# A change to a kernel

A Trainium2 kernel in raw Bass. Each change is traced through the code before it is run; then its result is given, and at the end why.

## The inputs

The reference program's inputs, by name, type and shape:

~~~text
L0_attn_x: float32 [4, 512, 128]
L0_attn_w_qkv: float32 [384, 128]
L0_attn_b_qkv: float32 [384]
L0_attn_w_out: float32 [128, 128]
L0_attn_b_out: float32 [128]
L0_ffn_Wg: float32 [128, 8]
L0_ffn_W1: float32 [8, 128, 256]
L0_ffn_b1: float32 [8, 256]
L0_ffn_W2: float32 [8, 256, 128]
L0_ffn_b2: float32 [8, 128]
L0_c: float32 [4, 128]
L0_wmod: float32 [128, 768]
L1_attn_Wq: float32 [128, 128]
L1_attn_Wk: float32 [128, 128]
L1_attn_Wv: float32 [128, 128]
L1_attn_Wo: float32 [128, 128]
L1_attn_bo: float32 [128]
L1_attn_betas: float32 [1, 4, 1, 1]
L1_attn_mem: float32 [4, 32, 32]
L1_attn_z: float32 [4, 32, 1]
L1_ffn_Wqkv: float32 [6, 128, 3072]
L1_ffn_q_scale: float32 [6, 64]
L1_ffn_k_scale: float32 [6, 64]
L1_ffn_Wo: float32 [6, 1024, 128]
L1_ffn_ln_g: float32 [6, 128]
L1_ffn_ln_b: float32 [6, 128]
L1_ffn_W1: float32 [6, 128, 682]
L1_ffn_b1: float32 [6, 682]
L1_ffn_W2: float32 [6, 341, 128]
L1_ffn_b2: float32 [6, 128]
L1_c: float32 [4, 128]
L1_wmod: float32 [128, 768]
~~~

## The kernel

This version passes the check below. Parts that the changes do not touch are left out, as marked.

~~~python
import math
from contextlib import ExitStack
import numpy as np
import concourse.bass as bass
from concourse import mybir
F32 = mybir.dt.float32
F32R = mybir.dt.float32r
BF16 = mybir.dt.bfloat16
ALU = mybir.AluOpType
ACT = mybir.ActivationFunctionType
AX = mybir.AxisListType
P = 128
B = 4
S = 512
T = S // P
# ... lines 16 to 20 left out
DEPTH, HL, DL, WIN = 6, 16, 64, 32
# ... lines 22 to 64 left out
    def __init__(self, eng, sem, base=0):
        self.eng, self.sem, self.base, self.n = eng, sem, base, 0
# ... lines 67 to 80 left out
def build(nc, ins, out):
    ctx = ExitStack()
    with ctx:
        def sb(name, shape, dt=F32):
            return ctx.enter_context(nc.sbuf_tensor(name, shape, dt))
        def here():
            return (nc.sbuf_base + 31) // 32 * 32
        def sem(name):
            return ctx.enter_context(nc.semaphore(name))
# ... lines 90 to 133 left out
        YT = sb("YT", [P, B * S])
# ... lines 135 to 155 left out
        class Area:
            def __init__(self):
                self.at = 0
            def take(self, *shape, part=P):
                n = int(np.prod(shape))
                v = arena[0:part, self.at:self.at + n]
# ... lines 162 to 212 left out
        def H(b):
            return YT[:, b * S:(b + 1) * S]
        def rows(b):
            return YT[:, b * S:(b + 1) * S].rearrange("p (t k) -> p t k", k=P)
        a = Area()
        xsF, hB = xcur[:, 0, :], hT[:, 0, :]
# ... lines 219 to 232 left out
        ri = a.take(HL)
        PT = a.take(PAIRS, P)
        oT = a.take(PAIRS, 2 * P)
        ge = a.take(FFC, S)
        w1_hi = nc.alloc_sbuf_tensor_at("w1_hi", [P, 2 * DI], F32R, offset=arena_at + 4 * a.at)
        a.take(2 * DI)
        fa = a.take(FFC, S)
        oT_last = Vt[:, 0:2, :].rearrange("p t n -> p (t n)").rearrange("p (a q) -> p a q", q=2 * P)
        V2 = slab[:, 0:G * INNER].rearrange("p (b w f) -> p b w f", b=2, w=G)
        On = slab[:, G * INNER:(G + 1) * INNER]
        fin = rb.rearrange("p k n -> p (k n)").rearrange("p (b s) -> p b s", b=B)
        fout = ra.rearrange("p r k n -> p (r k n)")[:, 0:B * S].rearrange("p (b s) -> p b s", b=B)
        pj = ctx.enter_context(nc.psum_tensor("pj", [P, 2, S], F32))
        tr = ctx.enter_context(nc.psum_tensor("tr", [P, 2, S], F32))
        sc = ctx.enter_context(nc.psum_tensor("sc", [P, 2, S], F32))
        oo = ctx.enter_context(nc.psum_tensor("oo", [P, 2, S], F32))
        STACK = [pj[:, 0], pj[:, 1], tr[:, 0], tr[:, 1]]
        SBANK = [pj[:, 0], pj[:, 1], sc[:, 0]]
        TBANK = [tr[:, 0], tr[:, 1], sc[:, 1]]
        AUX = oo[:, 1]
        ld_const = sem("ld_const")
        ld_late = sem("ld_late")
        ld_x = [sem(f"ld_x{b}") for b in range(B)]
        ld_mid = sem("ld_mid")
        ld_q, ld_k, ld_v, ld_wo, ld_ff = sem("ld_q"), sem("ld_k"), sem("ld_v"), sem("ld_wo"), sem("ld_ff")
        st_out = sem("st_out")
        dve_c, pool_c = sem("dve_c"), sem("pool_c")
        zeroed = sem("zeroed")
        set_tr = sem("set_tr")
        set_ev = sem("set_ev")
        silu_e, silu_d = sem("silu_e"), sem("silu_d")
        x_tr, x_in = sem("x_tr"), sem("x_in")
        mod_ok = sem("mod_ok")
        ln_in, ln_var, ln_rstd, ln_norm, ln_back, ln_out = (
            sem("ln_in"), sem("ln_var"), sem("ln_rstd"), sem("ln_norm"), sem("ln_back"), sem("ln_out"))
        qk_mm, qk_ev, v_mm, v_ev = sem("qk_mm"), sem("qk_ev"), sem("v_mm"), sem("v_ev")
        q_masked = sem("q_masked")
        st_mm, st_hi, st_lo = sem("st_mm"), sem("st_hi"), sem("st_lo")
        scores, biased, probs, p_tr, pe_dve, pe_act, pv_done = (
            sem("scores"), sem("biased"), sem("probs"), sem("p_tr"), sem("pe_dve"), sem("pe_act"),
            sem("pv_done"))
        o_copied, o_tr, o_tok = sem("o_copied"), sem("o_tr"), sem("o_tok")
        of_tr, of_ev, prj, x_add = sem("of_tr"), sem("of_ev"), sem("prj"), sem("x_add")
        elu_m, elu_e, elu_s, mem_mm, mixed = (
            sem("elu_m"), sem("elu_e"), sem("elu_s"), sem("mem_mm"), sem("mixed"))
        am_ok = sem("am_ok")
        lg_mm, lg_sub, lg_exp, routed, s_tr, s_ev = (
            sem("lg_mm"), sem("lg_sub"), sem("lg_exp"), sem("routed"), sem("s_tr"), sem("s_ev"))
        m_h, m_relu, m_bc, m_sc, m_y = (
            sem("m_h"), sem("m_relu"), sem("m_bc"), sem("m_sc"), sem("m_y"))
        gate_out = sem("gate_out")
        gate_in = [sem(f"gate_in{n}") for n in range(NE)]
        y_in = sem("y_in")
        xs_h, xs_m, xs_l, tabs = sem("xs_h"), sem("xs_m"), sem("xs_l"), sem("tabs")
        wh_ok, wl_ok = (sem("wq_h"), sem("wk_h"), sem("wv_h")), (sem("wq_l"), sem("wk_l"), sem("wv_l"))
        pj_mm, sq_ev, rot_ev, ss_ok, qk_rdy, v_cp = (
            sem("pj_mm"), sem("sq_ev"), sem("rot_ev"), sem("ss_ok"), sem("qk_rdy"), sem("v_cp"))
        qk_tr, qk_cp, sc_mm, t_sub, e_exp, ri_ok = (
            sem("qk_tr"), sem("qk_cp"), sem("sc_mm"), sem("t_sub"), sem("e_exp"), sem("ri_ok"))
        e_tr, on_ok, on_tr = sem("e_tr"), sem("on_ok"), sem("on_tr")
# ... lines 293 to 298 stand in the diff
            sem("w1_mm"), sem("gelu_ev"), sem("ff_ev"), sem("w2_mm"), sem("y_ff"))
        lnb_in, lnb_var, lnb_rstd, lnb_norm, lnb_back, lnb_out = (
            sem("lnb_in"), sem("lnb_var"), sem("lnb_rstd"), sem("lnb_norm"), sem("lnb_back"), sem("lnb_out"))
        masked, tab_ok = sem("masked"), sem("tab_ok")
        x_fin, f_tr, f_cp = sem("x_fin"), sem("f_tr"), sem("f_cp")
        ln_bn, ln_ag, lnb_bn, lnb_ag = sem("ln_bn"), sem("ln_ag"), sem("lnb_bn"), sem("lnb_ag")
        mx_ok, sm_ok, r_ok, sum_ok = sem("mx_ok"), sem("sm_ok"), sem("r_ok"), sem("sum_ok")
        pow_ok, log_ok, newt = sem("pow_ok"), sem("log_ok"), sem("newt")
        LNA = (ln_in, ln_var, ln_rstd, ln_norm, ln_back, ln_out, ln_bn, ln_ag)
        LNB = (lnb_in, lnb_var, lnb_rstd, lnb_norm, lnb_back, lnb_out, lnb_bn, lnb_ag)
        NORMS = [("A", 0), ("A", 1), ("A", 2), ("B", 0), ("A", 3), ("B", 1), ("B", 2), ("B", 3),
                 ("C", 0), ("C", 1), ("C", 2), ("C", 3), ("D", 0), ("D", 1), ("D", 2), ("D", 3)]
        NORM_AT = {n_: i for i, n_ in enumerate(NORMS)}
        ENTERED = {n_: i for i, n_ in enumerate(n_ for n_ in NORMS if n_[0] != "A")}
        NORM_BANKS = {n_: (sc[:, 1], oo[:, 1]) for n_ in NORMS}
        for b_ in range(B):
            NORM_BANKS["A", b_] = (None, AUX)
            NORM_BANKS["D", b_] = (oo[:, 0], oo[:, 1])
        for b_ in range(B - 1):
            NORM_BANKS["B", b_] = (AUX, AUX)
        NORM_BANKS["D", 0] = (AUX, AUX)
        NORM_BANKS["C", 3] = (oo[:, 0], oo[:, 1])
        LN_COLS = {"A": (CA, SA), "B": (CB, SB), "C": (6 + CA, 6 + SA), "D": (6 + CB, 6 + SB)}
        LD_W = (ld_q, ld_k, ld_v)
        LNB_BANKS = (sc[:, 1], oo[:, 0])
        def wait(eng, s_, v_):
            if v_ > 0:
                eng.wait_ge(s_, v_)
        block = ctx.enter_context(nc.Block())
        N_CONST = []
        NB = DEPTH * B
        NTILE = NB * T
        def LC(m, k, w=P):
            return lcol[0:w, m // B, k:k + 1]
        class Slot:
            def __init__(self, l, b, t):
                self.l, self.b, self.t = l, b, t
                self.n = l * B + b
                self.g = self.n * T + t
                first, last = l == 0, l == DEPTH
                self.later = 0 < l < DEPTH
                self.new = not last
                self.c_ = t < 1 and b == 0 if last else not (first and b == 0 and t < 1)
                self.d_ = t < 2 and b == 0 if last else not (first and b == 0 and t < 2)
                self.m1 = None if (first and b < 1) or (last and b > 0) else self.n - 1
                self.m2 = None if first and b < 2 else self.n - 2
                self.l1 = l if b >= 1 else l - 1
                self.l2 = l if b >= 2 else l - 1
                self.mw, self.iw = (self.n, 0) if t == 3 else (self.m1, t + 1)
                self.lw = l if t == 3 or b >= 1 else l - 1
                self.yw = (b if t == 3 else (b - 1) % B) * S + self.iw * P
                self.y0, self.y1, self.y2 = ((b - k) % B * S for k in range(3))
                self.ahead = None if last or (b == B - 1 and l == DEPTH - 1) else (b + 1) % B * S
        def run_slots(slot):
            for l in range(DEPTH):
                for b in range(B):
                    for t in range(T):
                        slot(Slot(l, b, t))
        TA, TZ, MY, MZ = NTILE - 2, NTILE - 1, NB - 2, NB - 1
        def gated(m, k):
            return m + 1 if m < MY else MY + (m - MY) * FFC + k + 1
        LAST_FF = {MY: (pj, sc, pj), MZ: (pj, sc, tr)}
        LAST_DOWN = {MY: oo[:, 1], MZ: oo[:, 0]}
        LAST_NORM = (tr[:, 0], tr[:, 1])
        LAST_TURN = (oo[:, 0], oo[:, 1], oo[:, 1], pj[:, 0])
        @block.sync
        def _(sp):
# ... lines 366 to 421 left out
            def wo_weights(l):
                wait(sp, wo_mm, l * (T * B))
# ... lines 424 to 448 left out
            def slot(s_):
# ... lines 450 to 452 left out
                layer_end = s_.ahead is not None and b == B - 1 and t == T - 1
# ... lines 454 to 500 left out
        def _(pe):
# ... lines 502 to 545 left out
            def stack_banks(k, b, lo, hi):
                for i in range(lo, hi):
# ... lines 548 to 572 left out
            def group_out(k, g):
                gb = places(k)[3]
                pe.wait_ge(o_copied, gb + g + 1)
                for t in range(T):
                    last = tp(oo[:, 0, t * P:(t + 1) * P], OTs[:, t * P:(t + 1) * P])
# ... lines 578 to 588 left out
            def weigh(k, g, i, lo, hi):
                nh = places(k)[0]
                for j in range(lo, hi):
                    for r in range(4):
                        h, q = 4 * g + r, slice(32 * r, 32 * r + 32)
                        last = mm(oo[q, 0, i * P:(i + 1) * P], VH[(h // nh + k) % 2][:, j, h % nh, :],
# ... lines 595 to 640 left out
            def first_layer(h):
# ... lines 642 to 644 left out
                if b < B - 1:
# ... lines 646 to 657 left out
                    for f, i in enumerate(FILL.get(r, ())):
# ... lines 659 to 662 left out
                        stack(0, b + 1, i, oo[:, 0] if f else AUX)
                    if r == 12:
                        pe.wait_ge(o_tok, h // 4 - 1)
                        value_rows(0, b + 1, oo[:, 0])
# ... lines 667 to 704 left out
            def down(j):
                b, n = divmod(j, NE)
                if n == 0:
# ... lines 708 to 712 left out
                    mm(oo[:, 0], mb2[:, :], sT[0:NE, :], stop=False)
                pe.wait_ge(m_sc, j + 1)
                for c in range(2):
                    last = mm(oo[:, 0], mw2[:, n, c, :], hsc[:, j % 2, c, :], start=False,
                              stop=(n == NE - 1 and c == 1))
                last.then_inc(m_y, 1)
            def beside(b, n):
# ... lines 720 to 735 left out
                if b >= 2:
# ... lines 737 to 739 left out
                    if n == 3:
                        memory(b - 2, (sc[:, 1], oo[:, 1]))
# ... lines 742 to 773 left out
            def second_layer():
# ... lines 775 to 797 left out
                out_turn(1, 1, oo[:, 0])
# ... lines 799 to 802 left out
                out_project(1, 1, oo[:, 0])
# ... lines 804 to 827 left out
                for u in range(2):
                    mm(sc[:, u], ident[:, :], YT[:, 0:S])
# ... lines 830 to 902 left out
            def values(n, g, t, i):
# ... lines 904 to 907 left out
                for pr in range(4 * i, 4 * i + 4):
                    for u in range(2):
                        d = slice(u * DL, (u + 1) * DL)
                        for w in range(G):
                            q = slice(w * WIN, (w + 1) * WIN)
                            last = mm(oo[q, u, pr * DL:(pr + 1) * DL], PT[d, pr, q],
# ... lines 914 to 925 left out
            def slot(s_):
                l, b, t, n, g = s_.l, s_.b, s_.t, s_.n, s_.g
                new, c_, d_, m1, m2 = s_.new, s_.c_, s_.d_, s_.m1, s_.m2
# ... lines 929 to 938 left out
                        pe.wait_ge(qk_cp, g * 4)
                    turn_both(g, t, 0)
                def turn_k():
                    if d_:
                        pe.wait_ge(pt_cp, (g - 1) * 2)
                    else:
                        pe.wait_ge(qk_cp, (g - 1) * 4 + 2)
                    turn_both(g - 1, t - 1, 1)
                def probs():
                    pe.wait_ge(e_exp, g - 1)
                    for j in range(2):
                        if c_:
                            pe.wait_ge(qk_cp, (g - 1) * 4 + j + 1)
                        else:
                            pe.wait_ge(o_cp, (g - 3) * 2 + j + 1)
                        turn_probs(g - 2, j)
                def values_(i):
                    if i == 0 and s_.mw is not None:
                        pe.wait_ge(y_att, s_.mw * T + s_.iw + 1)
                    if i == 0 and t == 0 and m2 is not None:
                        pe.wait_ge(lnb_out, m2 + 1)
                    if i == 0 and 1 <= t < 3 and m2 is not None:
                        pe.wait_ge(up_cp, m2 * 4 + 2 * t)
                    if i == 0 and t == 3 and m2 is not None:
                        pe.wait_ge(ff_ev, gated(m2, 2))
                    values(n2, g - 2, t2, i)
                def out_():
                    if c_:
                        pe.wait_ge(qk_cp, g * 4)
                    else:
                        pe.wait_ge(pt_cp, (g - 1) * 2)
                    turn_out(g - 2)
                def wo_quarter(m, i):
                    pe.wait_ge(o_cp, (m * T + i + 1) * 2)
                    tok, held = slice(i * P, (i + 1) * P), slice(i % 2 * P, (i % 2 + 1) * P)
                    for p_ in range(PAIRS):
                        last = mm(oo[:, 1, tok], wo[:, p_, :], oT[:, p_, held], start=(p_ == 0),
                                  stop=(p_ == PAIRS - 1))
                    last.then_inc(wo_mm, 1)
                def ff_down(m):
                    pe.wait_ge(ff_ev, gated(m, 2))
                    pe.wait_ge(ff_early, m + 1)
                    if b == 2:
                        pe.wait_ge(ld_ff, s_.l2 * 48 + 48)
                    pe.wait_ge(t_sub, g - 1)
                    for k, (o, w) in enumerate(CH):
                        last = mm(sc[:, 0], w2[0:w, k, :], fa[0:w, k, :], start=(k == 0), stop=(k == FFC - 1))
                    last.then_inc(w2_mm, 1)
                if b == 0 and t == 0:
                    pe.wait_ge(wl_ok[0], l + 1)
                queries(0)
                if s_.mw is not None:
                    if b == 0 and t == 3:
                        pe.wait_ge(ld_wo, l * 16 + 16)
                    if 1 <= t < 3 and m2 is not None:
                        pe.wait_ge(up_cp, m2 * 4 + 2 * t - 1)
                    if t == 3 and m2 is not None:
                        pe.wait_ge(gelu_ev, gated(m2, 2))
                    wait(pe, on_ok, g * 2 - 4)
# ... lines 998 to 1004 stand in the diff
                    crossing(g, 1)
                if g == 1:
                    turn_both(0, 0, 0)
                if t == 3 and m2 is not None:
                    ff_down(m2)
                if d_:
                    probs()
                if b == 0 and t == 0:
                    pe.wait_ge(wl_ok[1], l + 1)
                project(g, t, 2)
                if g == 0:
                    crossing(g, 1)
                if g == 2:
                    pe.wait_ge(y_in, B + 1)
                if d_:
                    values_(0)
                project(g, t, 3)
                crossing(g, 2)
                if c_:
                    turn_k()
                if d_:
                    values_(1)
                if b == 0 and t == 0:
                    pe.wait_ge(wl_ok[2], l + 1)
                project(g, t, 4)
                if g == 1:
                    pe.wait_ge(zeroed, 10)
                if c_:
                    window_scores(g - 1, (t - 1) % T, 0)
                if d_:
                    out_()
                if t < 3 and m2 is not None:
                    if b == 2 and t == 0:
                        pe.wait_ge(w1_l, s_.l2 + 1)
                    if t == 0:
                        pe.wait_ge(hb_h, m2 + 1)
                    pe.wait_ge(on_ok, g * 2 - 2)
                    ff_up(m2, t, oo)
                if t == 3 and m1 is not None:
                    pe.wait_ge(on_ok, g * 2 - 2)
                    norm_back(LNB, LNB_BANKS[1], m1)
                if c_:
                    window_scores(g - 1, (t - 1) % T, 1)
                if c_:
                    turn_q()
                project(g, t, 5)
            def final(b):
                pe.wait_ge(x_fin, b + 1)
                for t in range(T):
                    last = tp(LAST_TURN[b][:, t * P:(t + 1) * P], fin[:, b, t * P:(t + 1) * P])
                last.then_inc(f_tr, 1)
            def last_out_project(lo, hi):
                tok = slice(lo * P, hi * P)
                for p_ in range(PAIRS):
                    held = oT[:, p_, P:2 * P] if lo == 1 else oT_last[:, p_, :]
                    last = mm(oo[:, 0 if lo == 1 else 1, tok], wo[:, p_, :], held, start=(p_ == 0),
                              stop=(p_ == PAIRS - 1))
                last.then_inc(wo_mm, 1)
            def last_down(m):
                for k, (o, w) in enumerate(CH):
                    pe.wait_ge(ff_ev, gated(m, k))
                    last = mm(LAST_DOWN[m], w2[0:w, k, :], fa[0:w, k, :], start=(k == 0), stop=(k == FFC - 1))
                last.then_inc(w2_mm, 1)
            def drain():
                pe.wait_ge(v_cp, TZ * 2 + 2)
                pe.wait_ge(hb_h, MY + 1)
                ff_up(MY, 0, LAST_FF[MY][0])
                pe.wait_ge(e_exp, TA + 1)
                for j in range(2):
                    pe.wait_ge(qk_cp, TZ * 4 + j + 1)
                    turn_probs(TA, j)
                values(NB - 1, TA, T - 2, 0)
                pe.wait_ge(pt_cp, TA * 2 + 2)
                turn_both(TZ, T - 1, 1)
                values(NB - 1, TA, T - 2, 1)
                window_scores(TZ, T - 1, 0)
                window_scores(TZ, T - 1, 1)
                pe.wait_ge(qk_cp, TZ * 4 + 4)
                turn_out(TA)
                final(0)
                final(1)
                pe.wait_ge(e_exp, TZ + 1)
                for j in range(2):
                    pe.wait_ge(o_cp, TA * 2 + j + 1)
                    turn_probs(TZ, j)
                pe.wait_ge(f_cp, 2)
                values(NB - 1, TZ, T - 1, 0)
                values(NB - 1, TZ, T - 1, 1)
                pe.wait_ge(t_sub, TZ + 1)
                ff_up(MY, 1, LAST_FF[MY][1])
                pe.wait_ge(pt_cp, TZ * 2 + 2)
                turn_out(TZ)
                last_out_project(1, 2)
                pe.wait_ge(o_cp, NTILE * 2)
# ... lines 1099 to 1105 stand in the diff
                pe.wait_ge(hb_h, MZ + 1)
                for k in range(FFC):
                    ff_up(MZ, k, LAST_FF[MZ][k])
                final(2)
                last_down(MZ)
                final(B - 1)
            run_slots(slot)
            drain()
        @block.vector
        def _(ve):
            v = nc.vector
            def ln_stats(sems, bank, k, entered):
                if entered is not None:
                    ve.wait_ge(sems[0], entered + 1)
                for t in range(T):
                    last = v.bn_stats(stats[:, t, :], bank[:, t * P:(t + 1) * P])
                last.then_inc(sems[6], 1)
                ve.wait_ge(sems[6], k + 1)
                for t in range(T):
                    last = v.bn_aggr(mv[:, t, :], stats[:, t, :])
                last.then_inc(sems[7], 1)
            def ln_apply(sems, bank, k):
                ve.wait_ge(sems[2], k + 1)
                for t in range(T):
                    last = v.tensor_scalar(xn[:, t, :], bank[:, t * P:(t + 1) * P], mv[:, t, 0:1],
                                           rstd[:, t:t + 1], ALU.subtract, ALU.mult)
                last.then_inc(sems[3], 1)
            def ln_first(m, b):
                if m == "A":
                    ve.wait_ge(ld_x[b], 16)
                    ln_stats(LNA, H(b), NORM_AT[m, b], None)
                else:
                    ln_stats(LNA, NORM_BANKS[m, b][0], NORM_AT[m, b], ENTERED[m, b])
            def ln_second(m, b):
                k = NORM_AT[m, b]
                if k >= 1:
                    ve.wait_ge(ln_back, k)
                ln_apply(LNA, H(b) if m == "A" else NORM_BANKS[m, b][0], k)
            ch = Chain(ve, dve_c)
            for u_ in range(2):
                v.memset(VH[u_][:, :, 0:H0, D0 + 1:PADH], 0.0)
                v.memset(VH[u_][:, :, 0:H0, D0:D0 + 1], 1.0)
            v.memset(wst[:, :, :, :, 3 * GW:P], 0.0)
            ln_first("A", 0)
            ve.wait_ge(silu_e, 2)
            ch.do(v.tensor_scalar(cw[:, 1], cw[:, 0], 1.0, None, ALU.add))
            ch.do(v.reciprocal(cw[:, 0], cw[:, 1]))
            v.tensor_tensor(cw[:, 2], cw[:, 0], cT[:, :, :], ALU.mult).then_inc(silu_d, 1)
            ch.do(v.tensor_scalar(beta[:, 2, :], beta[:, 1, :], 1.0, None, ALU.add))
            ch.do(v.reciprocal(beta[:, 1, :], beta[:, 2, :]))
            ch.do(v.tensor_scalar(beta[:, 2, :], beta[:, 1, :], -1.0, 1.0, ALU.mult, ALU.add))
            for g in range(2):
                ve.wait_ge(set_tr, g + 1)
                v.tensor_copy(wT[:, 4 * g:4 * g + 4, :], tr[:, g].rearrange("p (a b) -> p a b", b=P)
                              ).then_inc(set_ev, 1)
            ve.wait_ge(set_ev, 2)
            for k in range(2):
                for j in range(2):
                    for c in range(3):
                        v.tensor_scalar(wst[:, k, j, :, c * GW:(c + 1) * GW],
# ... lines 1166 to 1176 left out
            for j in (CA, CB, 6 + CA, 6 + CB):
                v.tensor_scalar(modT[:, :, j], modT[:, :, j], 1.0, None, ALU.add)
# ... lines 1179 to 1187 left out
            for j in (GA, GB, 6 + GA, 6 + GB):
                ins_ = v.scalar_tensor_tensor(out=modT[:, :, j], in0=gsgn[:, :, j], scalar=-1.0,
                                              in1=modT[:, :, j], op0=ALU.add, op1=ALU.mult)
            ch.do(ins_)
            ve.sem_inc(mod_ok, 1)
            def low(k, b, i, bank):
# ... lines 1194 to 1197 left out
                v.scalar_tensor_tensor(out=dst, in0=bank[q], scalar=bst[q, k, j, g_:g_ + 1],
                                       in1=dst, op0=ALU.add, op1=ALU.subtract).then_inc(st_lo, 1)
            def value_rows(k, b, bank):
# ... lines 1201 to 1204 left out
                if k == 0:
                    for t in range(T):
                        ins_ = v.tensor_tensor(dst[:, t, :, 0:d], src[:, t],
                                               bv[:, :].rearrange("p (h d) -> p h d", d=d), ALU.add)
# ... lines 1209 to 1211 left out
            def stack_banks(k, b, lo, hi):
                for i in range(lo, hi):
# ... lines 1214 to 1217 left out
            def elu_sum(b):
                ve.wait_ge(elu_e, b + 1)
                v.scalar_tensor_tensor(out=sqT, in0=qTs, scalar=0.0, in1=eq_, op0=ALU.max,
                                       op1=ALU.add).then_inc(elu_s, 1)
            def memory(b, banks):
                ve.wait_ge(mem_mm, b + 1)
                for t in range(T):
                    z = (t % 2) * (P + H1) + P
                    ins_ = v.tensor_scalar(den[:, t, :], banks[t // 2][:, z:z + H1], 1e-6, None, ALU.add)
# ... lines 1227 to 1237 left out
            def mix(b):
# ... lines 1239 to 1245 left out
                v.tensor_tensor(o_, o_, AM(b), ALU.add).then_inc(mixed, 1)
            def add_out(k, b, bank):
                ve.wait_ge(prj, k * B + b + 1)
                g_ = 6 * k + GA
                ch.do(v.tensor_scalar(tmp[:, :], bank, bout[:, k:k + 1], modT[:, b, g_:g_ + 1],
                                      ALU.add, ALU.mult))
                v.tensor_tensor(X(b), X(b), tmp[:, :], ALU.add).then_inc(x_add, 1)
            def group_out(k, g):
# ... lines 1254 to 1259 left out
                i_ = oo[:, 0].rearrange("p (t h d) -> p t h d", t=T, d=PADH)
# ... lines 1261 to 1268 left out
            def heads(k, h0, h1, first, each):
                nh, hb, sbs, gb = places(k)
                bias = (alibi, causal)[k]
                for h in range(h0, h1 + 1):
                    first(h)
                    for i in range(T):
                        if h < h1:
# ... lines 1276 to 1280 left out
                            v.tensor_tensor_reduce(out=Ssb[:, n % 4, 0:w], in0=SBANK[n % 3][:, 0:w],
                                                   in1=bias[:, S - w:S], scale=-1.0, scalar=3e38,
                                                   op0=ALU.add, op1=ALU.min,
# ... lines 1284 to 1304 left out
            def first_layer(h):
# ... lines 1306 to 1308 left out
                if b < B - 1:
# ... lines 1310 to 1312 left out
                    for f, i in enumerate(FILL.get(r, ())):
                        low(0, b + 1, i, oo[:, 0] if f else AUX)
                    if r == 12:
                        value_rows(0, b + 1, oo[:, 0])
# ... lines 1317 to 1339 left out
            def route_sum(b):
                ve.wait_ge(lg_exp, b + 1)
                ch.do(v.tensor_reduce(rs4[:, 1], R[1], AX.X, ALU.add))
# ... lines 1343 to 1350 left out
            def route_pick(b, n):
                if n == 0:
                    pick(2, 3, 3, 4, 5, 0)
                else:
                    ch.do(v.scalar_tensor_tensor(out=R[6], in0=R[5], scalar=-2.0, in1=R[2], op0=ALU.mult,
                                                 op1=ALU.add))
                    pick(6, 4, 7, 8, 9, 1)
            def route_out(b):
                v.tensor_tensor(R[10], R[5], R[9], ALU.add)
                ch.do(v.tensor_tensor(rs4[:, 5], rs4[:, 3], rs4[:, 4], ALU.add))
# ... lines 1361 to 1363 left out
            def add_experts(b):
                ve.wait_ge(m_y, (b + 1) * NE)
                ch.do(v.tensor_scalar(tmp[:, :], oo[:, 0], modT[:, b, GB:GB + 1], None, ALU.mult))
                v.tensor_tensor(X(b), X(b), tmp[:, :], ALU.add).then_inc(x_add, 1)
            def experts():
                for j in range(NE * B):
# ... lines 1370 to 1393 left out
                    if b >= 2:
# ... lines 1395 to 1398 left out
                        if n == 3:
                            memory(b - 2, (sc[:, 1], oo[:, 1]))
# ... lines 1401 to 1417 left out
            def second_layer():
# ... lines 1419 to 1437 left out
                add_out(1, 1, oo[:, 0])
# ... lines 1439 to 1471 left out
            def table_rows(l, dst):
                for k in range(2):
                    qv = qks[:, k, l:l + 1, :]
                    v.tensor_tensor(dst[:, 2 * k], rot[:, 2 * k], qv.broadcast_to([P, T, DL]), ALU.mult)
                    for u in range(2):
                        h_ = slice(u * DL // 2, (u + 1) * DL // 2)
                        o_ = slice((1 - u) * DL // 2, (2 - u) * DL // 2)
                        last = v.tensor_tensor(dst[:, 2 * k + 1, :, h_], rot[:, 2 * k + 1, :, h_],
                                               qks[:, k, l:l + 1, o_].broadcast_to([P, T, DL // 2]),
                                               ALU.mult)
                return last
            stack_banks(0, 0, 0, 5)
            value_rows(0, 0, sc[:, 0])
            stack_banks(0, 0, 5, 8)
            heads(0, 0, B * H0, first_before, first_layer)
            ve.wait_ge(ld_late, n_late)
            experts()
            second_layer()
            def rotate(g, t, c):
                k, hf = c // 2, c % 2
                wait(ve, sum_ok, g * 2 + k - 1)
                ve.wait_ge(sq_ev, g * 4 + c + 1)
                src = pj[:, c % 2].rearrange("p (h u d) -> p h u d", u=2, d=DL // 2)
                tc_ = rtab[:, 2 * k, t, :].rearrange("p (u d) -> p u d", u=2)
                ts_ = rtab[:, 2 * k + 1, t, :].rearrange("p (u d) -> p u d", u=2)
                wide = [P, PAIRS, 2, DL // 2]
                co = slice(hf * S, (hf + 1) * S)
                v.tensor_tensor(ra[:, t % 2, k, co].rearrange("p (h u d) -> p h u d", u=2, d=DL // 2), src,
                                tc_.unsqueeze(1).broadcast_to(wide), ALU.mult)
                v.tensor_tensor(rb[:, k, co].rearrange("p (h u d) -> p h u d", u=2, d=DL // 2),
                                src[:, :, ::-1, :], ts_.unsqueeze(1).broadcast_to(wide), ALU.mult
                                ).then_inc(rot_ev, 1)
            def lengths(g, c):
                k, hf = c // 2, c % 2
                v.tensor_reduce(ss[:, k, hf * PAIRS:(hf + 1) * PAIRS, 0],
                                sq[:, c % 2].rearrange("p (h d) -> p h d", d=DL), AX.X, ALU.add
                                ).then_inc(ss_ok, 1)
            def clamp(g, k):
                ve.wait_ge(ss_ok, g * 4 + 2 * k + 2)
                wait(ve, qk_rdy, g * 2 - 2 + k + 1)
                v.tensor_reduce(rr[:, k, :], ss[:, k, :, :], AX.X, ALU.max).then_inc(r_ok, 1)
            def soft1(g):
                ve.wait_ge(sc_mm, g + 1)
                s_v = sc[:, :, :].rearrange("p u (a b) -> p (u a) b", b=2 * WIN)
                v.tensor_reduce(mx, s_v, AX.X, ALU.max).then_inc(mx_ok, 1)
                ve.wait_ge(mx_ok, g + 1)
                v.tensor_tensor(Tm.rearrange("p (a u) b -> p u a b", u=2),
                                sc[:, :, :].rearrange("p u (a b) -> p u a b", b=2 * WIN),
                                mx.rearrange("p (u a) -> p u a", u=2).unsqueeze(3)
                                .broadcast_to([P, 2, PAIRS, 2 * WIN]), ALU.subtract).then_inc(t_sub, 1)
            def row_sums(g):
                ve.wait_ge(e_exp, g + 1)
                v.tensor_reduce(sm, Ex, AX.X, ALU.add).then_inc(sm_ok, 1)
            def inverse_sums(g):
                ve.wait_ge(sm_ok, g + 1)
                v.reciprocal(ri, sm).then_inc(ri_ok, 1)
            def weighted(g):
                ve.wait_ge(ri_ok, g + 1)
                wait(ve, on_tr, g * 2)
                ve.wait_ge(o_mm, g + 1)
                for i in range(2):
                    a_ = slice(i * PAIRS // 2, (i + 1) * PAIRS // 2)
                    v.tensor_tensor(On.rearrange("p (a u d) -> p u a d", u=2, d=DL)[:, :, a_],
                                    oo[:, :, :].rearrange("p u (a d) -> p u a d", d=DL)[:, :, a_],
                                    ri.rearrange("p (a u) -> p u a", u=2)[:, :, a_].unsqueeze(3)
                                    .broadcast_to([P, 2, PAIRS // 2, DL]), ALU.mult).then_inc(on_ok, 1)
# ... lines 1538 to 1547 stand in the diff
                v.scalar_tensor_tensor(out=fa[0:w, k, :], in0=bank[0:w, 0], scalar=LC(m, 3 + k, w),
                                       in1=ge[0:w, k, :], op0=ALU.add, op1=ALU.mult).then_inc(ff_ev, 1)
# ... lines 1550 to 1558 stand in the diff
                wait(ve, qk_tr, (g - 2) * 4 + 2)
                if t == 3 and m2 is not None:
                    ff_gate(m2, 2, oo)
                rotate(g, t, 0)
# ... lines 1563 to 1570 stand in the diff
                rotate(g, t, 1)
                lengths(g, 1)
                if g > 0:
                    crossing(g, 2)
                if g == 0:
                    ve.wait_ge(zeroed, 10)
                if t == 3 and m1 is not None:
                    ln_apply(LNB, LNB_BANKS[0], m1)
                if t == 3 and m2 is not None:
                    y = YT[:, s_.y2:s_.y2 + S]
                    ve.wait_ge(w2_mm, m2 + 1)
                    v.scalar_tensor_tensor(out=y, in0=sc[:, 0], scalar=LC(m2, 2), in1=y,
                                           op0=ALU.add, op1=ALU.add).then_inc(y_ff, 1)
                if b == 0 and t == 0:
                    ve.wait_ge(tab_ok, l * 2 + 2)
                wait(ve, qk_tr, (g - 2) * 4 + 4)
                rotate(g, t, 2)
                if b == 0 and t == 0:
                    weights_low(l, 2)
                if d_:
                    row_sums(g - 2)
                clamp(g, 0)
                if d_:
                    inverse_sums(g - 2)
                    weighted(g - 2)
                rotate(g, t, 3)
                lengths(g, 2)
                crossing(g, 3)
# ... lines 1599 to 1606 stand in the diff
            def final_sum(b):
                if b == 0:
                    ve.wait_ge(sum_ok, NTILE * 2)
                ve.wait_ge(y_ff, (DEPTH - 1) * B + b + 2)
                v.scalar_tensor_tensor(out=fin[:, b, :], in0=YT[:, b * S:(b + 1) * S],
                                       scalar=modT[:, b, 6 + GB:7 + GB], in1=XT[:, b * S:(b + 1) * S],
                                       op0=ALU.mult, op1=ALU.add).then_inc(x_fin, 1)
            def final_copy(b):
                ve.wait_ge(f_tr, b + 1)
                v.tensor_copy(fout[:, b, :], LAST_TURN[b]).then_inc(f_cp, 1)
            def last_attention(lo, hi):
                b = (B - 1) * S
                part = YT[:, b + lo * P:b + hi * P]
                ve.wait_ge(wo_mm, MZ * T + lo + 1)
                v.tensor_tensor(part, oo[:, 0 if lo == 1 else 1, lo * P:hi * P], part, ALU.add).then_inc(y_att, 1)
            def last_sum(m):
                b = m % B * S
                ve.wait_ge(w2_mm, m + 1)
                v.scalar_tensor_tensor(out=YT[:, b:b + S], in0=LAST_DOWN[m], scalar=LC(m, 2),
                                       in1=YT[:, b:b + S], op0=ALU.add, op1=ALU.add).then_inc(y_ff, 1)
            def drain():
                final_sum(0)
                final_sum(1)
                row_sums(TA)
                inverse_sums(TA)
                weighted(TA)
                soft1(TZ)
                final_copy(0)
                final_copy(1)
                row_sums(TZ)
                inverse_sums(TZ)
                weighted(TZ)
                ff_gate(MY, 0, LAST_FF[MY][0])
                ff_gate(MY, 1, LAST_FF[MY][1])
                last_attention(1, 2)
                last_attention(2, 4)
                ln_stats(LNB, LAST_NORM[0], MZ, MZ)
                ff_gate(MY, 2, LAST_FF[MY][2])
                ln_apply(LNB, LAST_NORM[0], MZ)
                last_sum(MY)
                final_sum(2)
                for k in range(FFC):
                    ff_gate(MZ, k, LAST_FF[MZ][k])
                final_copy(2)
                last_sum(MZ)
                final_sum(3)
                final_copy(3)
            run_slots(slot)
            drain()
        @block.scalar
        def _(ac):
            def act(o, i, f, **k):
                return nc.scalar.activation(o, i, f, **k)
            def function_tables(which):
                nc.scalar.add_instruction(mybir.InstLoadActFuncSet(
                    name=nc.get_next_instruction_name(), act_func_set_id=which, ins=[], outs=[]))
            function_tables(LOG_EXP)
            ac.wait_ge(ld_const, n_const)
            act(cw[:, 0], cT[:, :, :], ACT.Exp, scale=-1.0).then_inc(silu_e, 1)
            act(beta[:, 1, :], beta[:, 0, :], ACT.Exp, scale=-1.0).then_inc(silu_e, 1)
# ... lines 1667 to 1679 left out
            def stack_banks(k, b, lo, hi):
                for i in range(lo, hi):
# ... lines 1682 to 1691 left out
            def group_out(k, g):
# ... lines 1693 to 1696 left out
                act(OTs, oo[:, 0], ACT.Copy).then_inc(o_copied, 1)
# ... lines 1698 to 1723 left out
            def first_layer(h):
# ... lines 1725 to 1727 left out
                if b < B - 1:
                    if r == 2:
                        norm_end("A", b + 1)
                    for f, i in enumerate(FILL.get(r, ())):
                        high(0, b + 1, i, oo[:, 0] if f else AUX)
# ... lines 1733 to 1767 left out
            def second_layer():
# ... lines 1769 to 1778 left out
                out_copy(1, 1, oo[:, 0])
# ... lines 1780 to 1783 left out
                def ending(h):
# ... lines 1785 to 1788 left out
                    if h == 16:
# ... lines 1790 to 1792 left out
                        shifted(xs_hi, YT[:, 0:S], 0, P).then_inc(xs_h, 1)
# ... lines 1794 to 1808 left out
            def shifted(dst, y, lo, hi):
                act(dst[0:hp, lo:hi], y[0:hp, lo:hi], ACT.Copy)
                a_ = max(lo, 1)
                return act(dst[hp:P, a_:hi], y[hp:P, a_ - 1:hi - 1], ACT.Copy)
# ... lines 1813 to 1877 left out
            def slot(s_):
                l, b, t, n, g = s_.l, s_.b, s_.t, s_.n, s_.g
                new, c_, d_, m1, m2 = s_.new, s_.c_, s_.d_, s_.m1, s_.m2
                g2, t2 = g - 2, (t - 2) % T
                layer_end = s_.ahead is not None and b == B - 1 and t == T - 1
# ... lines 1883 to 1916 left out
                if c_ and t == 3:
                    if m2 is not None:
                        ac.wait_ge(y_ff, m2 + 2)
                    if m1 is not None:
                        ac.wait_ge(lnb_norm, m1 + 1)
# ... lines 1922 to 1928 left out
                if s_.ahead is not None and t == 1:
# ... lines 1930 to 1932 left out
                    shifted(xs_hi, YT[:, s_.ahead:s_.ahead + S], 0, P).then_inc(xs_h, 1)
                if t == 2 and m2 is not None:
# ... lines 1935 to 1940 left out
                if t == 0:
                    wait(ac, pj_mm, n * (6 * T))
                    shifted(xs_hi, YT[:, s_.y0:s_.y0 + S], P, S).then_inc(xs_h, 1)
                wait(ac, o_mm, g - T + 2)
                copy_v(g, t, 0)
                if d_:
                    wait(ac, wo_mm, g2 - 1)
                    take_out(g2, t2, 0)
                    take_out(g2, t2, 1)
                if t < 2 and m2 is not None:
# ... lines 1951 to 1953 left out
                    take_up(m2, t, oo)
                if t == 2 and m2 is not None:
                    gelu(m2, 2, oo)
                    function_tables(LOG_EXP)
                if t == 3 and m1 is not None:
                    ln_finish(LNB, LNB_BANKS[1], m1, LC(m1, 0), LC(m1, 1), hB)
                    hidden_high(m1)
# ... lines 1961 to 1965 left out
            def drain():
# ... lines 1967 to 1987 left out
                ac.wait_ge(y_att, MZ * T + 3)
                shifted(xsF, YT[:, (B - 1) * S:B * S], 0, S).then_inc(xs_f, 1)
                gelu(MY, 2, LAST_FF[MY][2])
                ln_finish(LNB, LAST_NORM[1], MZ, LC(MZ, 0), LC(MZ, 1), hB)
                hidden_high(MZ)
                for k in range(FFC):
                    gelu(MZ, k, LAST_FF[MZ][k])
# ... lines 1995 to 1997 left out
        def _(gp):
# ... lines 1999 to 2004 left out
            def power(sems, k):
                gp.wait_ge(sems[7], k + 1)
                p_.tensor_scalar(rstd[:, :], mv[:, :, 1], 1.0, EPS, ALU.mult, ALU.add).then_inc(sems[1], 1)
# ... lines 2008 to 2025 left out
            for area in (xs_hi[:, 0:1].bitcast(F32), xs_lo[:, 0:1].bitcast(F32), xsF[:, 0:1],
# ... lines 2027 to 2032 left out
            def add_parts(g, t, k):
                gp.wait_ge(rot_ev, g * 4 + 2 * k + 2)
                r_ = ra[:, t % 2, k, :]
                p_.tensor_tensor(r_, r_, rb[:, k, :], ALU.add).then_inc(sum_ok, 1)
            def newton(g, k):
# ... lines 2038 to 2042 left out
                p_.tensor_scalar(rl[:, k, :], rl[:, k, :], -0.5, 1.5, ALU.mult, ALU.add).then_inc(newt, 1)
# ... lines 2044 to 2051 left out
            def low_half(k, y, lo, hi):
                gp.wait_ge(xs_h, k)
                hp = P // 2
                p_.tensor_tensor(xs_lo[0:hp, lo:hi], y[0:hp, lo:hi], xs_hi[0:hp, lo:hi], ALU.subtract
                                 ).then_inc(xs_m, 1)
                gp.wait_ge(xs_m, k)
                a_ = max(lo, 1)
                p_.tensor_tensor(xs_lo[hp:P, a_:hi], y[hp:P, a_ - 1:hi - 1], xs_hi[hp:P, a_:hi], ALU.subtract
# ... lines 2060 to 2073 left out
            def tables(l):
                wait(gp, tab_ok, l * 2)
                for k in range(2):
                    qv = qks[:, k, l:l + 1, :]
                    p_.tensor_tensor(rnext[:, 2 * k], rot[:, 2 * k], qv.broadcast_to([P, T, DL]), ALU.mult)
                    for u in range(2):
                        h_ = slice(u * DL // 2, (u + 1) * DL // 2)
                        o_ = slice((1 - u) * DL // 2, (2 - u) * DL // 2)
                        last = p_.tensor_tensor(rnext[:, 2 * k + 1, :, h_], rot[:, 2 * k + 1, :, h_],
                                                qks[:, k, l:l + 1, o_].broadcast_to([P, T, DL // 2]), ALU.mult)
                last.then_inc(tabs, 1)
            def slot(s_):
                l, b, t, n, g = s_.l, s_.b, s_.t, s_.n, s_.g
                if t == 3 and s_.m1 is not None:
                    power(LNB, s_.m1)
# ... lines 2089 to 2091 left out
                if t == 0 and s_.m2 is not None:
# ... lines 2093 to 2096 left out
                if t == 0:
                    low_half(n * 2 + 2, YT[:, s_.y0:s_.y0 + S], P, S)
                if s_.ahead is not None and t == 1:
                    low_half(n * 2 + 3, YT[:, s_.ahead:s_.ahead + S], 0, P)
                if b == B - 1 and t == 2 and l < DEPTH - 1:
                    tables(l + 1)
                if s_.ahead is not None and b == B - 1 and t == T - 1:
# ... lines 2104 to 2107 left out
                if t == 2 and s_.m2 is not None:
# ... lines 2109 to 2113 left out
                if s_.ahead is not None and b == B - 1 and t == T - 1:
# ... lines 2115 to 2118 left out
            low_half(1, YT[:, 0:S], 0, P)
# ... lines 2120 to 2126 left out
            power(LNB, MZ)
            hidden_low(MZ)
# ... lines 2129 to 2146 left out
~~~

## The check

Each version is built for the chip and then run in the instruction-level simulator with its race detector on. The run must end, and the outputs must be finite and agree with the reference within bounds. A version can fail by a data race, a semaphore race, a deadlock, NaN or inf, wrong values, a read of memory that it has not written, or a refusal by the build. The simulator fills memory that was never written with NaN and refuses most reads of bytes that still belong to an earlier tile.

## Change 1, to the kernel above

~~~diff
--- before.py
+++ after.py
@@ -293,6 +293,7 @@
         v2_in = (sem("v2_even"), sem("v2_odd"))
         pt_cp, o_mm, o_cp, wo_mm, y_att, xs_f = (
             sem("pt_cp"), sem("o_mm"), sem("o_cp"), sem("wo_mm"), sem("y_att"), sem("xs_f"))
+        xs_part = sem("xs_part")
         up_cp, ge_early, ff_early = sem("up_cp"), sem("ge_early"), sem("ff_early")
         ld_w1, w1_h, w1_l, hb_h, hb_l = sem("ld_w1"), sem("w1_h"), sem("w1_l"), sem("hb_h"), sem("hb_l")
         w1_mm, gelu_ev, ff_ev, w2_mm, y_ff = (
@@ -998,7 +999,7 @@
                     wo_quarter(s_.mw, s_.iw)
                 if t == 3 and m1 is not None:
                     pe.wait_ge(t_sub, g - 1)
-                    pe.wait_ge(xs_f, m1 + 1)
+                    pe.wait_ge(xs_part, m1 * T + T)
                     norm_in(LNB, LNB_BANKS[0], xsF)
                 queries(1)
                 if g > 0:
@@ -1099,7 +1100,7 @@
                 last_out_project(2, 4)
                 pe.wait_ge(ff_ev, gated(MY, 0))
                 ff_up(MY, 2, LAST_FF[MY][2])
-                pe.wait_ge(xs_f, MZ + 1)
+                pe.wait_ge(xs_f, 1)
                 norm_in(LNB, LAST_NORM[0], xsF)
                 last_down(MY)
                 norm_back(LNB, LAST_NORM[1], MZ)
@@ -1538,10 +1539,6 @@
             def weights_low(l, k):
                 ve.wait_ge(wh_ok[k], l + 1)
                 v.tensor_tensor(w_lo[:, k, :], wqkv[:, k, :], w_hi[k][:, :], ALU.subtract).then_inc(wl_ok[k], 1)
-            def shift_hidden(m, y):
-                ve.wait_ge(y_att, m * T + T)
-                v.tensor_copy(xsF[0:P // 2, :], YT[0:P // 2, y:y + S])
-                v.tensor_copy(xsF[P // 2:P, 1:S], YT[P // 2:P, y:y + S - 1]).then_inc(xs_f, 1)
             def ff_gate(m, k, bank):
                 w = CH[k][1]
                 ve.wait_ge(gelu_ev, gated(m, k))
@@ -1550,9 +1547,19 @@
             def slot(s_):
                 l, b, t, n, g = s_.l, s_.b, s_.t, s_.n, s_.g
                 new, c_, d_, m1, m2 = s_.new, s_.c_, s_.d_, s_.m1, s_.m2
+                def shifted_attention():
+                    part = YT[:, s_.yw:s_.yw + P]
+                    lo, h_ = s_.iw * P, P // 2
+                    n_ = min(P, S - 1 - lo)
+                    ve.wait_ge(wo_mm, s_.mw * T + s_.iw + 1)
+                    if t == 3 and m1 is not None:
+                        ve.wait_ge(lnb_in, m1 + 1)
+                    v.tensor_tensor(xsF[0:h_, lo:lo + P], oo[0:h_, 1, lo:lo + P], part[0:h_, :], ALU.add)
+                    v.tensor_tensor(xsF[h_:P, lo + 1:lo + 1 + n_], oo[h_:P, 1, lo:lo + n_], part[h_:P, 0:n_],
+                                    ALU.add).then_inc(xs_part, 1)
                 def add_attention():
                     part = YT[:, s_.yw:s_.yw + P]
-                    ve.wait_ge(wo_mm, s_.mw * T + s_.iw + 1)
+                    ve.wait_ge(xs_part, s_.mw * T + s_.iw + 1)
                     v.tensor_tensor(part, oo[:, 1, s_.iw * P:(s_.iw + 1) * P], part, ALU.add).then_inc(y_att, 1)
                 if b == 0 and t == 0:
                     ve.wait_ge(tab_ok, l * 2 + 1)
@@ -1563,8 +1570,10 @@
                 if t == 3 and m1 is not None:
                     ln_stats(LNB, LNB_BANKS[0], m1, m1)
                 if s_.mw is not None:
+                    shifted_attention()
+                lengths(g, 0)
+                if s_.mw is not None:
                     add_attention()
-                lengths(g, 0)
                 crossing(g, 1)
                 if g == 0:
                     crossing(g, 2)
@@ -1599,8 +1608,6 @@
                 lengths(g, 3)
                 clamp(g, 1)
                 crossing(g, 4)
-                if t == 2 and m1 is not None:
-                    shift_hidden(m1, s_.y1)
                 if c_:
                     soft1(g - 1)
             ve.sem_inc(y_ff, 1)
~~~

### Trace

1. Hunks in order.
- Semaphores: adds `xs_part`.
- PE slot: `norm_in(LNB, LNB_BANKS[0], xsF)` now waits `xs_part >= m1*T+T` instead of `xs_f >= m1+1`.
- PE drain: the `xs_f` wait goes from `MZ+1` to 1.
- DVE: `shift_hidden` is removed (wait on `y_att`, two copies YT to `xsF`, increment of `xs_f`).
- DVE slot: new `shifted_attention` reads `oo[:, 1]` and `YT`, writes `xsF`, waits `wo_mm` and at t==3 `lnb_in`, increments `xs_part`. `add_attention` waits `xs_part` instead of `wo_mm`.
- DVE order: `shifted_attention`, `lengths(g, 0)`, `add_attention`.
- DVE: the call of `shift_hidden` at t==2 is removed.

2. Schedule of quarters. `self.mw, self.iw = (self.n, 0) if t == 3 else (self.m1, t + 1)`.
- Slot (n=0, t=0..2): m1 None, no call.
- (0,3): mw=0, iw=0, `xs_part` becomes 1.
- (1,0), (1,1), (1,2): mw=0, iw=1,2,3, values 2, 3, 4.
- (1,3): m1=0, PE waits `xs_part >= 4`; DVE writes quarter 0 of block 1, value 5.
- Middle: (12,3) has m1=11, PE waits 48, reached in (12,2).
- Last: NB=24, MZ=23. (23,3) has m1=22, waits 92, and then gives 93 = 23*4+0+1.
In every slot the count after `shifted_attention` equals `mw*T+iw+1`, the value `add_attention` waits for.

3. Can different increments meet an `xs_part` wait? One engine increments it, once per slot. Increment m1*4+5 sits behind `lnb_in >= m1+1`, the first member of LNB, which `ln_stats` waits on before reading the bank. The body of `norm_in` is left out. By that use it is the producer, and it stands after PE's wait for m1*4+4. DVE's own wait stands between consecutive increments. The counts are unambiguous.

4. `xs_f`. The printed increments were 23 from `shift_hidden` (m1=0..22) plus one in the ScalarE drain, 24 = MZ+1, matching the old constant. With the 23 gone, `shifted(xsF, ...).then_inc(xs_f, 1)` gives 1, and PE waits 1. Other waits on `xs_f` may stand in omitted ScalarE, GpSimd or SP lines; none is printed.

5. Deadlock at t==3? DVE order: `ff_gate`, `rotate(g,t,0)`, `ln_stats` (waits `lnb_in >= m1+1`), `shifted_attention`. The new `lnb_in` wait repeats one DVE has just passed. PE's `xs_part >= m1*4+4` is raised in slot t==2, earlier in DVE's stream than the old `xs_f`, which came at the end of that slot. It needs `wo_mm` from PE's slot t==2 and, for PE's part, nothing later. `values_(0)` still gets `y_att` before `crossing(g, 1)` on DVE; only `lengths(g, 0)` moved ahead, and it has no wait. No cycle forms.

6. Shapes and coverage of `xsF`.
- iw=0: lo=0, n_=min(128,511)=128, upper half writes columns 1..128.
- iw=1: 129..256. iw=2: 257..384.
- iw=3: lo=384, n_=127, columns 385..511, in bounds.
The lower half writes 0..511 over four quarters. Upper column 0 stays unwritten, as under `1:S` before, and `xsF[:, 0:1]` is in GpSimd's `for area in` list at set-up, whose body is left out. Values: `xsF[upper, c+1] = oo[c] + YT_old[yw-relative c]`, equal to the shifted copy of the updated YT, since `add_attention` computes the same sum with the same operand order.

7. Legality. Each new `tensor_tensor` has one PSUM input and one SBUF input; the Trainium skill, PSUM — Partial Sum Buffer, allows at most one tensor input from PSUM. All three operands start at partition 0, or all at 64. Output dtype and view of `xsF` are as in the removed copies, and the output does not overlap `part`.

8. YT: read then overwritten on DVE. `shifted_attention` reads `part`, `add_attention` writes it. The wait on `xs_part` names the second instruction. The Trainium skill, PSUM — Partial Sum Buffer, states the VectorE queue is strict FIFO, and the first instruction only reads YT and `oo`. As for earlier writers of `part`, `add_attention` already read those bytes one instruction position away. The `wo_mm` order for `add_attention` is inherited: it waits for `xs_part`, whose instruction came after the `wo_mm` wait.

9. PSUM `oo[:, 1]`. The next PE write to that bank is `values`, behind `y_att >= mw*T+iw+1`. `y_att` comes from `add_attention`, which is behind `xs_part`. The new reads are therefore finished before PE rewrites. The reads start after `wo_mm`, which is attached to the last matmul of `wo_quarter`. ScalarE's use of `oo` (`gelu(m2, 2, oo)`, `take_up`) is fenced by PE's waits before `wo_quarter`, so it precedes the new reads through `wo_mm`.

10. `xsF` written earlier than before: who still reads it? The old write of block m came at the end of slot (m+1, 2); now quarter 0 is written in slot (m, 3), right after `norm_in` of block m-1 read the buffer. That is the `lnb_in >= m1+1` wait. Quarters 1..3 follow later on the same engine after that wait. The printed readers of `xsF` are `norm_in` only; `ln_stats` and `ln_apply` read `LNB_BANKS[0]`, and `ln_finish` writes `hB`. For (0,3), m1 is None and no LNB read exists yet.

11. Aliasing of `xsF`. `xsF = xcur[:, 0, :]`, and the definition of `xcur` and its uses in the first two layers are left out. The first write moves from slot (1,2) to (0,3). DVE has by then run `second_layer()` and waits `wo_mm >= 1`, which PE raises after its own `second_layer`, so PE and DVE uses from that phase are behind it. The GpSimd set-up on column 0: DVE waits `zeroed >= 10` at g==0, before g=3; the increment itself is left out. The lower-half write of column 0 relied on the same order before.

12. PE read after write. `norm_in` at (m+1,3) waits for the eighth instruction of the block. The first instruction of the last pair carries no increment, the same form as the removed pair of copies, and completes ahead of it in the FIFO queue. Overlap between DVE writes: upper column 128 is written by quarter 0 only, lower columns are disjoint, so no two writes of one block collide. Across blocks the rewrite is ordered through `xs_part`, PE, `lnb_in`.

13. Drain. DVE now writes quarter 0 of block 23 in (23,3), and ScalarE later rewrites all of `xsF`. ScalarE waits `y_att >= MZ*T+3 = 95`; `y_att` 93 comes from `add_attention` after `xs_part` 93, then 94 and 95 from `last_attention`. The write-after-write is ordered, and ScalarE reads the fully updated YT.

14. Removed waits. `y_att >= m*T+T` ordered the YT copy after the add; no such read remains. It also let later DVE instructions know the add was complete; the later `y_ff` update of that YT block at (m+2,3) follows `w2_mm`, and PE waits `y_att` in `values_(0)` earlier. `lengths(g, 0)` relies on `sq_ev` in `rotate`, still ahead of it.

15. Weighing. No printed line yields a race, miscount or wrong value. The riskiest new access is the early write of `xsF[:, 0:129]` at t==3 against PE's `norm_in` read, closed by `ve.wait_ge(lnb_in, m1 + 1)`. The residual risks are an omitted reader of `xcur` (a data race) and an omitted wait on `xs_f` (a hang). The version is expected to pass.

Verdict before the run: it passes the check (chance of passing: 80 in 100).

### Result

The version passed the check.

## Why change 1 passed

A near version failed with a data race:

~~~text
RaceCondition: Single-core race (core 0)
WRITE(YT) without proper synchronization with prior op READ(YT) which is DVE instruction #1499, but this WRITE is only synchronized with DVE instructions through #1495.
Prior Instruction I-31846 : DVE TensorTensor wait:S[wo_mm]>=1 out=[dt.float32@xcur_set:[[1024, 64], [1, 128]]] in=[dt.float32@oo_set+512:[[1024, 64], [1, 128]], dt.float32@YT_set:[[2048, 64], [1, 128]]] op=AluOpType.add 
Current Instruction I-31848 : DVE TensorTensor out=[dt.float32@YT_set:[[2048, 128], [1, 128]]] in=[dt.float32@oo_set+512:[[1024, 128], [1, 128]], dt.float32@YT_set:[[2048, 128], [1, 128]]] op=AluOpType.add  update:S[y_att]++1
~~~

From that version to this one (the hunks that bear on the fault; 2 others are left out):

~~~diff
--- before.py
+++ after.py
@@ -294,4 +294,5 @@
         pt_cp, o_mm, o_cp, wo_mm, y_att, xs_f = (
             sem("pt_cp"), sem("o_mm"), sem("o_cp"), sem("wo_mm"), sem("y_att"), sem("xs_f"))
+        xs_part = sem("xs_part")
         up_cp, ge_early, ff_early = sem("up_cp"), sem("ge_early"), sem("ff_early")
         ld_w1, w1_h, w1_l, hb_h, hb_l = sem("ld_w1"), sem("w1_h"), sem("w1_l"), sem("hb_h"), sem("hb_l")
@@ -1547,17 +1548,18 @@
                 l, b, t, n, g = s_.l, s_.b, s_.t, s_.n, s_.g
                 new, c_, d_, m1, m2 = s_.new, s_.c_, s_.d_, s_.m1, s_.m2
-                def add_attention():
+                def shifted_attention():
                     part = YT[:, s_.yw:s_.yw + P]
-                    lo, hi, h_ = s_.iw * P, (s_.iw + 1) * P, P // 2
+                    lo, h_ = s_.iw * P, P // 2
+                    n_ = min(P, S - 1 - lo)
                     ve.wait_ge(wo_mm, s_.mw * T + s_.iw + 1)
                     if t == 3 and m1 is not None:
                         ve.wait_ge(lnb_in, m1 + 1)
-                    v.tensor_tensor(xsF[0:h_, lo:hi], oo[0:h_, 1, lo:hi], part[0:h_, :], ALU.add)
-                    n_ = min(P, S - 1 - lo)
-                    last = v.tensor_tensor(xsF[h_:P, lo + 1:lo + 1 + n_], oo[h_:P, 1, lo:lo + n_],
-                                           part[h_:P, 0:n_], ALU.add)
-                    if s_.iw == T - 1:
-                        last.then_inc(xs_f, 1)
-                    v.tensor_tensor(part, oo[:, 1, lo:hi], part, ALU.add).then_inc(y_att, 1)
+                    v.tensor_tensor(xsF[0:h_, lo:lo + P], oo[0:h_, 1, lo:lo + P], part[0:h_, :], ALU.add)
+                    v.tensor_tensor(xsF[h_:P, lo + 1:lo + 1 + n_], oo[h_:P, 1, lo:lo + n_], part[h_:P, 0:n_],
+                                    ALU.add).then_inc(xs_part, 1)
+                def add_attention():
+                    part = YT[:, s_.yw:s_.yw + P]
+                    ve.wait_ge(xs_part, s_.mw * T + s_.iw + 1)
+                    v.tensor_tensor(part, oo[:, 1, s_.iw * P:(s_.iw + 1) * P], part, ALU.add).then_inc(y_att, 1)
                 if b == 0 and t == 0:
                     ve.wait_ge(tab_ok, l * 2 + 1)
@@ -1569,6 +1571,8 @@
                     ln_stats(LNB, LNB_BANKS[0], m1, m1)
                 if s_.mw is not None:
+                    shifted_attention()
+                lengths(g, 0)
+                if s_.mw is not None:
                     add_attention()
-                lengths(g, 0)
                 crossing(g, 1)
                 if g == 0:
~~~

The weakest place is `part` of YT on VectorE. The two new `tensor_tensor` instructions read it, and the in-place add then overwrites it. The line that keeps this right is `ve.wait_ge(xs_part, s_.mw * T + s_.iw + 1)` in `add_attention`, met by `.then_inc(xs_part, 1)` on the second reader. The first call has mw=0, iw=0 and waits for 1.

The near version issued all three back to back with no wait between them. Its message names the pair: I-31846 reads partitions 0 to 63 of YT behind `wo_mm>=1`, and I-31848 writes all 128 while synchronized "only through #1495", short of the reader, #1499.

The rule comes from the message: a VectorE write must be ordered by a wait or an explicit drain after earlier reads of the same bytes, even VectorE's own. The pass shows that a wait on the later reader's increment also covers the earlier reader. The kernel before the change had no such readers ahead of the add; its copies came after a `y_att` wait.

The Trainium skill, VectorE: DVE Perf Modes, measures stale data for same-engine read-after-write. Whether the near version would give wrong values on a chip was not tested, and this pass settles nothing about the chip.

The trace in hindsight. Step 8 decided it: it named the YT read-then-overwrite and the `xs_part` wait. One inference went beyond the wording of the page cited. Step 7 says "the removed copies" share dtype and view, which holds, and step 12 says PE "waits for the eighth instruction" and the uncounted one "completes ahead of it in the FIFO queue"; the PSUM page states strict FIFO queues, completion order goes beyond that wording, in step 12 as in the same use of FIFO order for the first reader in step 8, and the checker had already accepted the form in the removed pair of copies of the version before the change, as step 12 notes. The counts 4, 48, 92, 93, 95, 24 and n_=127 recount correctly. Steps 3, 4, 6 and 11 rested on left-out lines (`norm_in`, other `xs_f` waits, the GpSimd set-up, `xcur`). The pass settles, for the simulator, both residual doubts of step 15.

To carry over. When a raw Bass change adds a reader of an SBUF range just ahead of an in-place write of that range on the same engine, check that an explicit drain or a wait that covers the last reader, such as one on a semaphore it increments, stands before the write, and recount that wait's value on the first and last trips.
